# A change to a kernel

A Trainium2 kernel in Tile for eight cores. Each change is traced through the code before it is run; then its result is given, and at the end why.

## The inputs

From the reference program:

~~~python
kernel_name = 'mk_metaformer_d1_conv_nchw256_r4_0c400a'
_drawn_inputs = setup_float32
def setup_float32(seed: int=0):
    np.random.seed(seed)
    _w = jnp.asarray
    def _rec_inputs():
        import jax
        import jax.numpy as jnp
        _gk = jax.random.key(0)
        x = -0.0003957 + 1 * jax.random.normal(jax.random.fold_in(_gk, 1), (16, 64, 56, 56), jnp.float32)
        return x
    x = _rec_inputs()
    def _L0_conv_setup():
        import jax, jax.numpy as jnp
        import numpy as np
        B, C, H, W = (16, 64, 56, 56)
        K = 7
        G = 16
        RR = 4
        CR = C // RR
        EPS = 1e-05
        key = jax.random.key(0)
        ks = jax.random.split(key, 7)
        s1 = 1.0 / np.sqrt(C)
        s2 = 1.0 / np.sqrt(CR)
        return {'x': jax.random.normal(ks[0], (B, C, H, W), jnp.float32), 'w1': jax.random.uniform(ks[1], (CR, C), jnp.float32, -s1, s1), 'b1': jax.random.uniform(ks[2], (CR,), jnp.float32, -s1, s1), 'gamma': jnp.ones((CR,), jnp.float32), 'beta': jnp.zeros((CR,), jnp.float32), 'w2': jax.random.uniform(ks[3], (K * K * G, CR), jnp.float32, -s2, s2), 'b2': jax.random.uniform(ks[4], (K * K * G,), jnp.float32, -s2, s2)}
    _L0_conv_all = _L0_conv_setup()
    _L0_conv_in = {k: v for k, v in _L0_conv_all.items() if k in ('w1', 'b1', 'gamma', 'beta', 'w2', 'b2')}
    del _L0_conv_all
    def _L0_ffn_setup():
        import jax, jax.numpy as jnp
        import numpy as np
        TOP_K = 2
        key = jax.random.key(0)
        ks = jax.random.split(key, 4)
        B, L, D, H, E = (8, 1024, 64, 256, 8)
        s = 0.02
        return {'x': jax.random.normal(ks[0], (B, L, D), jnp.float32), 'Wg': jax.random.normal(ks[1], (D, E), jnp.float32) * s, 'bg': jnp.zeros((E,), jnp.float32), 'W1': jax.random.normal(ks[2], (E, D, H), jnp.float32) * s, 'b1': jnp.zeros((E, H), jnp.float32), 'W2': jax.random.normal(ks[3], (E, H, D), jnp.float32) * s, 'b2': jnp.zeros((E, D), jnp.float32)}
    _L0_ffn_all = _L0_ffn_setup()
    _L0_ffn_in = {k: v for k, v in _L0_ffn_all.items() if k in ('Wg', 'bg', 'W1', 'b1', 'W2', 'b2')}
    del _L0_ffn_all
    return {'x': x, 'L0_conv_w1': _L0_conv_in['w1'], 'L0_conv_b1': _L0_conv_in['b1'], 'L0_conv_gamma': _L0_conv_in['gamma'], 'L0_conv_beta': _L0_conv_in['beta'], 'L0_conv_w2': _L0_conv_in['w2'], 'L0_conv_b2': _L0_conv_in['b2'], 'L0_ffn_Wg': _L0_ffn_in['Wg'], 'L0_ffn_bg': _L0_ffn_in['bg'], 'L0_ffn_W1': _L0_ffn_in['W1'], 'L0_ffn_b1': _L0_ffn_in['b1'], 'L0_ffn_W2': _L0_ffn_in['W2'], 'L0_ffn_b2': _L0_ffn_in['b2']}
def setup_float32(seed=0):
    import zlib
    import numpy as np
    out = dict(_drawn_inputs(seed))
    spreads = {'L0_conv_gamma': (1.0, 0.2),
     'L0_conv_beta': (0.0, 0.1),
     'L0_ffn_bg': (0.0, 0.496),
     'L0_ffn_b1': (0.0, 0.8),
     'L0_ffn_b2': (0.0, 0.368)}
    factors = {'L0_conv_b1': 8.0, 'L0_ffn_Wg': 2.804, 'L0_ffn_W1': 8.0, 'L0_ffn_W2': 7.475}
    for name, (base, spread) in spreads.items():
        noise = np.random.default_rng([zlib.crc32(name.encode()), seed]).standard_normal(out[name].shape)
        drawn = base * np.exp(spread * noise) if base else spread * noise
        out[name] = jnp.asarray(drawn.astype(out[name].dtype))
    for name, factor in factors.items():
        out[name] = (out[name] * factor).astype(out[name].dtype)
    return out
def setup_inputs():
    return {k: jnp.asarray(v).astype(jnp.bfloat16) for k, v in setup_float32(0).items()}
~~~

## The kernel

This version passes the check below.

~~~python
import numpy as np
import concourse.bass as bass
import concourse.tile as tile
from concourse import mybir
BF = mybir.dt.bfloat16
F32 = mybir.dt.float32
HF = mybir.dt.float16
ACT = mybir.ActivationFunctionType
ALU = mybir.AluOpType
AX = mybir.AxisListType
H = W = 56
PX = H * W
NB = 7
TS = 448
STEPS = (4, 8, 8, 8, 8, 8, 8, 4)
NS = len(STEPS)
H0 = [sum(STEPS[:s]) for s in range(NS)]
KK = 17
M7 = 7 * KK
WP = 62
ROW = WP * 128
def input_shard_spec():
    return {"x": (("core_a", "core_b", "hbm"), None, None, None)}
def _consts():
    c = np.zeros((128, 128 + 128 + 64 + 7 + 7 * 91 + 2 * M7 + 16), np.float32)
    o = 0
    blk = np.eye(64) - 1.0 / 64
    c[0:64, 0:64] = blk
    c[64:128, 64:128] = blk
    o = 128
    c[:, o : o + 128] = np.eye(128)
    o = 256
    c[0:64, o : o + 64] = np.eye(64)
    c[64:128, o : o + 64] = np.eye(64)
    o = 320
    for w in range(7):
        c[w * KK : (w + 1) * KK, o + w] = 1.0
    o = 327
    for w in range(7):
        for i in range(7):
            for j in range(7):
                c[i * 7 + j, o + w * 91 + i * 13 + w + j] = 1.0
    o = 327 + 637
    for w in range(7):
        for k in range(KK):
            c[k, o + w * KK + k] = 1.0
    o = 327 + 637 + M7
    for p in range(112):
        h2, wc = divmod(p, 56)
        c[p, o + wc % 7 * KK : o + wc % 7 * KK + KK] = 1.0
        c[p, o + M7 + h2 * 8 + wc // 7] = 1.0
    sel = np.zeros((128, M7), np.float32)
    for w in range(7):
        for v in range(7):
            for k in range(KK):
                sel[w * KK + k, v * KK + k] = 1.0 / 56.0
    return c.astype(np.float16), sel
def kernel(tc: tile.TileContext, ins: dict, outs: list) -> None:
    nc = tc.nc
    x = ins["x"]
    out = outs[0]
    groups = [list(range(8))]
    cnp, selnp = _consts()
    cdram = nc.inline_tensor(cnp, name="k_consts")
    sdram = nc.inline_tensor(selnp, name="k_sel")
    zdram = nc.inline_tensor(np.zeros(8192, np.float16), name="k_zero")
    with (
        tc.tile_pool(name="const", bufs=1) as cp,
        tc.tile_pool(name="big", bufs=1) as bp,
        tc.tile_pool(name="work", bufs=2) as wp,
        tc.tile_pool(name="psum", bufs=1, space=bass.MemoryType.PSUM) as pp,
        tc.tile_pool(name="dram", bufs=1, space=bass.MemoryType.DRAM) as dp,
    ):
        with tc.manual_schedule(engines={mybir.EngineType.PE, mybir.EngineType.Activation, mybir.EngineType.DVE, mybir.EngineType.Pool, mybir.EngineType.SP}):
            V, S, G, P = nc.vector, nc.scalar, nc.gpsimd, nc.tensor
            x_sb = bp.tile([128, PX], BF, name="x_sb")
            xf = x[:, :, :, :].rearrange("i c h w -> (i c) (h w)")
            cst = cp.tile([128, cnp.shape[1]], HF, name="cst")
            S.dma_start(out=cst[:, 0:256], in_=cdram[:, 0:256])
            n = PX // 4
            for q in range(4):
                nc.sync.dma_start(out=x_sb[:, q * n : (q + 1) * n], in_=xf[:, q * n : (q + 1) * n])
            w1t = cp.tile([16, 64], BF, name="w1t")
            S.dma_start(out=w1t[:], in_=ins["L0_conv_w1"][:, :])
            eps_ln = cp.tile([128, 1], F32, name="eps_ln")
            V.memset(eps_ln[:], 1e-6)
            eps_bn = cp.tile([128, 1], F32, name="eps_bn")
            V.memset(eps_bn[:], 1e-5)
            warm = cp.tile([128, 1], F32, name="warm")
            S.activation(warm[:], eps_bn[:], ACT.Sqrt)
            w1m = cp.tile([16, 1], F32, name="w1m")
            w1c = cp.tile([16, 128], HF, name="w1c")
            zt = cp.tile([128, 384], HF, name="zt")
            V.memset(zt[:], 0.0)
            s_w2 = cp.tile([49, 16, KK], BF, name="s_w2")
            sel_f = cp.tile([128, M7], F32, name="sel_f")
            cen = cst[:, 0:128]
            idn = cst[:, 128:256]
            ii = cst[:, 256:320]
            sel7 = cst[:, 320:327]
            selw = cst[0:112, 327 + 637 + M7 : 327 + 637 + 2 * M7]
            msk16 = cst[0:112, 327 + 637 + 2 * M7 : 327 + 637 + 2 * M7 + 16]
            mhalf = cp.tile([128, 8], F32, name="mhalf")
            G.memset(mhalf[:], -0.5)
            wgh = cp.tile([128, 16], HF, name="wgh")
            wglo = cp.tile([128, 16], HF, name="wglo")
            G.memset(wgh[:], 0.0)
            G.memset(wglo[:], 0.0)
            b2bd = cp.tile([16, 128], BF, name="b2bd")
            G.memset(b2bd[:], 0.0)
            w1s = cp.tile([128, 2048], HF, name="w1s")
            w1p = cp.tile([128, 7 * 136], HF, name="w1p")
            V.memset(w1p[:], 0.0)
            tw = cp.tile([128, 16, 128], HF, name="tw")
            V.memset(tw[:], 0.0)
            gb = cp.tile([KK, 2], BF, name="gb")
            V.memset(gb[:, 0:1], 0.0)
            V.memset(gb[:, 1:2], 1.0)
            st = cp.tile([128, 2], F32, name="st")
            V.memset(st[:], 0.0)
            tnt = [cp.tile([128, 4, 2, 64], HF, name=f"tnt{v}") for v in range(2)]
            for v in range(2):
                V.memset(tnt[v][:, :, :, 63:64], 1.0)
            V.tensor_reduce(out=w1m[:], in_=w1t[:], axis=AX.X, op=ALU.add)
            V.tensor_scalar(out=w1m[:], in0=w1m[:], scalar1=1.0 / 64, scalar2=None, op0=ALU.mult)
            V.tensor_tensor(
                out=w1c[:].rearrange("k (i c) -> k i c", i=2), in0=w1t[:].unsqueeze(1).broadcast_to([16, 2, 64]),
                in1=w1m[:].unsqueeze(2).broadcast_to([16, 2, 64]), op=ALU.subtract,
            )
            imt = [bp.tile([128, 8 * 8 * 128], HF, name=f"im{v}") for v in range(2)]
            G.dma_start(out=s_w2[:, :, 0:16], in_=ins["L0_conv_w2"][:, :].rearrange("(t g) k -> t g k", g=16))
            G.dma_start(out=s_w2[:, :, 16:17], in_=ins["L0_conv_b2"][:].rearrange("(t g k) -> t g k", g=16, k=1))
            G.dma_start(out=cst[:, 256:], in_=cdram[:, 256:])
            w1l = cp.tile([128, 2048], BF, name="w1l")
            w1r = cp.tile([128, 2048], BF, name="w1r")
            fw1 = ins["L0_ffn_W1"]
            for i in range(2):
                G.dma_start(
                    out=w1l[64 * i : 64 * i + 64, :].rearrange("c (e h) -> c e h", e=8),
                    in_=fw1[:, :, :].rearrange("e c h -> c e h"),
                )
            last = fw1[:, 63, :]
            G.dma_start(
                out=w1r[:].rearrange("c (e h) -> c e h", e=8),
                in_=bass.AP(last.tensor, last.offset, [[0, 128], [64 * 256, 8], [1, 256]]),
            )
            img_t = dp.tile([WP, WP, 128], HF, name="img_t")
            for a in (0, 59):
                G.dma_start(
                    out=img_t[a : a + 3, :, :].rearrange("w h c -> (w h c)").rearrange("(p f) -> p f", p=128),
                    in_=zt[:, 0:186],
                )
                G.dma_start(out=img_t[3:59, a : a + 3, :].rearrange("w h c -> w (h c)"), in_=zt[0:56, :])
            G.dma_start(out=gb[0:16, 0:1], in_=ins["L0_conv_gamma"][:].rearrange("(k o) -> k o", o=1))
            G.dma_start(out=gb[0:16, 1:2], in_=ins["L0_conv_beta"][:].rearrange("(k o) -> k o", o=1))
            G.dma_start(out=sel_f[:], in_=sdram[:, :])
            wgl = cp.tile([128, 2, 8], BF, name="wgl")
            wgd = cp.tile([128, 8], F32, name="wgd")
            w2s = cp.tile([128, 16, 64], BF, name="w2s")
            G.tensor_tensor(out=w1s[:], in0=w1l[:], in1=w1r[:], op=ALU.subtract)
            xnt = bp.tile([112, 28, 128], HF, name="xnt")
            ss = wp.tile([112, 56], F32, name="ssx", bufs=1)
            sd = wp.tile([112, 56], F32, name="sdx", bufs=1)
            rs = wp.tile([112, 56], F32, name="rsx", bufs=1)
            def center(b, t):
                for j in range(4):
                    q = 4 * b + j
                    P.matmul(t[:112, j * 128 : (j + 1) * 128], x_sb[:, q * 112 : (q + 1) * 112], cen, start=True, stop=True)
                return t[:112, :]
            def hpair():
                t = pp.tile([128, 2, 512], F32, name="cx", tag="h", bufs=2)
                return [t[:, 0, :], t[:, 1, :]]
            def rstd(f):
                S.activation(sd[:, f], ss[:, f], ACT.Sqrt, bias=eps_ln[:112, :], scale=1.0 / 64)
                V.reciprocal(rs[:, f], sd[:, f])
            def normalize(b, t):
                V.tensor_tensor(
                    out=xnt[:, 4 * b : 4 * b + 4, :].rearrange("p j (i c) -> p (j i) c", i=2),
                    in0=t.rearrange("p (g c) -> p g c", c=64),
                    in1=rs[:, 8 * b : 8 * b + 8].unsqueeze(2).broadcast_to([112, 8, 64]),
                    op=ALU.mult,
                )
            def put_img(b0, b1, eng=nc.sync):
                for h2 in range(2):
                    eng.dma_start(
                        out=img_t[3:59, 3 + 8 * b0 + h2 : 3 + 8 * b1 + h2 - 1 : 2, :],
                        in_=xnt[56 * h2 : 56 * h2 + 56, 4 * b0 : 4 * b1, :],
                    )
            def load_im(s, engines=(nc.sync,)):
                rb, h0 = STEPS[s], H0[s]
                im = imt[s % 2]
                for wb in range(8):
                    src = img_t[7 * wb : 7 * wb + 13, h0 : h0 + rb + 6, :]
                    engines[wb % len(engines)].dma_start(
                        out=im[0:91, wb * rb * 128 : (wb + 1) * rb * 128],
                        in_=bass.AP(src.tensor, src.offset, [[128, 7], [ROW, 13], [1, rb * 128]]),
                    )
            for b0, nb, tag in ((0, 2, "h"), (2, 2, "h"), (4, 1, "y"), (5, 1, "y"), (6, 1, "w")):
                if nb == 2:
                    t = pp.tile([128, 2, 512], F32, name="cx", tag="h", bufs=2)
                else:
                    t = pp.tile([128, 1, 512], F32, name="cx1", tag=tag, bufs=2 if tag == "y" else 1)
                for v in range(nb):
                    center(b0 + v, t[:, v, :])
                sq = wp.tile([112, 2, 512], BF, name="sq", bufs=2)
                S.activation(sq[:, 0:nb, :], t[:112, 0:nb, :], ACT.Square)
                V.tensor_reduce(
                    out=ss[:, 8 * b0 : 8 * (b0 + nb)], in_=sq[:, 0:nb, :].rearrange("p b (g c) -> p (b g) c", c=64),
                    axis=AX.X, op=ALU.add,
                )
                if b0 == 0:
                    psw = pp.tile([128, 512], F32, name="psw", tag="m", bufs=1)
                    P.matmul(psw[:, 0:16], w1c[:], idn[0:16, 0:16], start=True, stop=True)
                    V.tensor_copy(
                        w1p[:].rearrange("p (w f) -> p w f", f=136)[:, :, 0:16],
                        psw[:, 0:16].unsqueeze(1).broadcast_to([128, 7, 16]),
                    )
                if b0 == 2:
                    rstd(slice(0, 16))
                    c2 = hpair()
                    t0 = center(0, c2[0])
                    t1 = center(1, c2[1])
                    normalize(0, t0)
                    put_img(0, 1)
            normalize(1, t1)
            put_img(1, 2)
            rstd(slice(16, 56))
            raw = [pp.tile([128, 512], F32, name=f"raw{i}", tag="y", bufs=2) for i in range(2)]
            for w in range(7):
                for i in range(2):
                    P.matmul(
                        raw[i][:M7, 0:TS], w1p[64 * i : 64 * i + 64, w * M7 : (w + 1) * M7],
                        x_sb[64 * i : 64 * i + 64, w : w + 447 * 7 + 1 : 7], start=w == 0, stop=w == 6,
                    )
            load_im(0)
            rexp, rrep, rr, rawsb = [], [], [], []
            for i in range(2):
                a = wp.tile([112, 28, 16], HF, name="rexp")
                V.tensor_tensor(
                    out=a[:], in0=rs[:, i:56:2].unsqueeze(2).broadcast_to([112, 28, 16]),
                    in1=msk16.unsqueeze(1).broadcast_to([112, 28, 16]), op=ALU.mult,
                )
                rexp.append(a)
            for i in range(2):
                a = cp.tile([128, TS], F32, name=f"rawsb{i}")
                S.copy(a[:M7, :], raw[i][:M7, 0:TS])
                rawsb.append(a)
                t = pp.tile([128, 512], F32, name="rrep", tag=("w", "m")[i], bufs=1)
                P.matmul(t[:M7, 0:TS], selw, rexp[i][:].rearrange("p q f -> p (q f)"), start=True, stop=True)
                rrep.append(t)
            for w in range(7):
                ps = pp.tile([128, 512], F32, name="ps_tw", tag="y", bufs=2)
                P.matmul(
                    ps[:91, 0 : 16 * KK], cst[0:49, 327 + w * 91 : 327 + (w + 1) * 91],
                    s_w2[:].rearrange("t g k -> t (g k)"), start=True, stop=True,
                )
                S.copy(tw[0:91, :, w * KK : (w + 1) * KK], ps[:91, 0 : 16 * KK].rearrange("p (g k) -> p g k", g=16))
            bns = cp.tile([128, 2, 6], F32, name="bns")
            for i in range(2):
                V.tensor_tensor(out=rawsb[i][:M7, :], in0=rawsb[i][:M7, :], in1=rrep[i][:M7, 0:TS], op=ALU.mult)
                V.bn_stats(bns[:M7, i, :], rawsb[i][:M7, :])
            mv = cp.tile([128, 2], F32, name="mv")
            V.bn_aggr(mv[:M7, :], bns[:M7, :, :])
            V.tensor_copy(st[:M7, 0:1], mv[:M7, 0:1])
            V.scalar_tensor_tensor(
                out=st[:M7, 1:2], in0=mv[:M7, 0:1], scalar=mv[:M7, 0:1], in1=mv[:M7, 1:2], op0=ALU.mult, op1=ALU.add
            )
            stall = cp.tile([128, 8, 2], F32, name="stall")
            with tc.collective(replica_groups=groups, shared_outs=[stall[:]], sems=1) as cc:
                (recv,) = cc.sems
                inc = cc.remote_dma_broadcast_einops(stall[:], st[:], remote_sem=recv, repeat="R p f -> S p R f")
                cc.wait_inc(recv, inc, acquire=[stall[:]])
            psg = pp.tile([128, 512], F32, name="ps_gb", tag="y", bufs=2)
            P.matmul(psg[:M7, 0:2], cst[0:KK, 327 + 637 : 327 + 637 + M7], gb[:], start=True, stop=True)
            gbr = cp.tile([128, 2], F32, name="gbr")
            V.tensor_copy(gbr[:M7, :], psg[:M7, 0:2])
            load_im(1, (nc.gpsimd, nc.sync))
            c2 = hpair()
            for b in (2, 3):
                normalize(b, center(b, c2[b % 2]))
            wg = ins["L0_ffn_Wg"]
            for i in range(2):
                G.dma_start(out=wgl[64 * i : 64 * i + 64, 0, :], in_=wg[:, :])
            wgrow = wg[63, :]
            G.dma_start(out=wgl[:, 1, :], in_=bass.AP(wgrow.tensor, wgrow.offset, [[0, 128], [1, 8]]))
            for i in range(2):
                G.dma_start(
                    out=w1s[64 * i + 63 : 64 * i + 64, :],
                    in_=ins["L0_ffn_b1"][:, :].rearrange("(o e) h -> o (e h)", o=1),
                )
            for i in range(2):
                G.dma_start(out=b2bd[8 * i : 8 * i + 8, 64 * i : 64 * i + 64], in_=ins["L0_ffn_b2"][:, :])
            for v in range(2):
                z = zdram[0:1]
                G.dma_start(out=imt[v][91:128, :], in_=bass.AP(z.tensor, z.offset, [[0, 37], [1, 8192]]))
            G.dma_start(out=w2s[:], in_=ins["L0_ffn_W2"][:, :, :].rearrange("e (a p) c -> p (e a) c", a=2))
            G.tensor_tensor(out=wgd[:], in0=wgl[:, 0, :], in1=wgl[:, 1, :], op=ALU.subtract)
            for i in range(2):
                p = slice(64 * i, 64 * i + 64)
                f = slice(8 * i, 8 * i + 8)
                G.tensor_copy(wgh[p, f], wgd[p, :])
                G.tensor_tensor(out=wglo[p, f], in0=wgd[p, :], in1=wgh[p, f], op=ALU.subtract)
            for i in range(2):
                G.dma_start(
                    out=wgh[64 * i + 63 : 64 * i + 64, 8 * i : 8 * i + 8],
                    in_=ins["L0_ffn_bg"][:].rearrange("(o e) -> o e", o=1),
                )
            psn = pp.tile([128, 512], F32, name="ps_st", tag="m", bufs=1)
            P.matmul(psn[:M7, 0:16], sel_f[:M7, :], stall[:M7].rearrange("p r f -> p (r f)"), start=True, stop=True)
            bnp = cp.tile([128, 8], F32, name="bnp")
            nv, sdb, rsd, sca, nms, shf = (bnp[:M7, j : j + 1] for j in range(6))
            tot = bnp[:M7, 6:8]
            V.tensor_reduce(out=tot, in_=psn[:M7, 0:16].rearrange("p (r f) -> p f r", f=2), axis=AX.X, op=ALU.add)
            V.scalar_tensor_tensor(out=nv, in0=tot[:, 0:1], scalar=tot[:, 0:1], in1=tot[:, 1:2], op0=ALU.mult, op1=ALU.subtract)
            V.tensor_scalar(out=nv, in0=nv, scalar1=0.0, scalar2=None, op0=ALU.min)
            S.activation(sdb, nv, ACT.Sqrt, bias=eps_bn[:M7, :], scale=-1.0)
            c2 = hpair()
            normalize(4, center(4, c2[0]))
            put_img(2, 5, S)
            V.reciprocal(rsd, sdb)
            V.tensor_tensor(out=sca, in0=gbr[:M7, 0:1], in1=rsd, op=ALU.mult)
            V.tensor_tensor(out=nms, in0=tot[:, 0:1], in1=sca, op=ALU.mult)
            V.tensor_tensor(out=shf, in0=gbr[:M7, 1:2], in1=nms, op=ALU.subtract)
            r_sb = bp.tile([128, 2, TS], F32, name="r_sb")
            for s0 in (0, 1, NS - 1):
                rb = STEPS[s0]
                n = NS - 2 if s0 == 1 else 1
                for i in range(2):
                    f = slice(8 * H0[s0], 8 * (H0[s0] + n * rb))
                    S.activation(
                        r_sb[:M7, i, f].rearrange("p (s w h) -> p s w h", w=8, h=rb),
                        rawsb[i][:M7, f].rearrange("p (s h w) -> p s w h", w=8, h=rb),
                        ACT.Relu, bias=shf, scale=sca,
                    )
            normalize(5, center(5, c2[1]))
            normalize(6, center(6, hpair()[0]))
            put_img(5, 7)
            S.activation(warm[:], eps_bn[:], ACT.Gelu)
            prods, x2s, tns, wts, wbcs, gtss, hss = {}, {}, {}, {}, {}, {}, {}
            def conv(s, j):
                rb = STEPS[s]
                if j == 0:
                    prods[s] = wp.tile([M7, 64, 128], HF, name="prod", bufs=2)
                nc_ = 64 // rb
                i, cb = divmod(j, rb)
                imv = imt[s % 2][:, 0 : 8 * rb * 128].rearrange("p (a c) -> p a c", c=128)
                rv = r_sb[:M7, i, 8 * H0[s] : 8 * (H0[s] + rb)]
                if s < 2:
                    if j % 2 == 1:
                        return
                    y = pp.tile([128, 2, 512], F32, name="yy", tag="h", bufs=2)
                    nb, kr = 2, 91
                else:
                    y = pp.tile([128, 1, 512], F32, name="y", tag="y", bufs=2)
                    nb, kr = 1, 128
                for v in range(nb):
                    yv = y[:, v, :].rearrange("p (a c) -> p a c", c=nc_)
                    for gi in range(nc_ // 4):
                        c0 = nc_ * (cb + v) + 4 * gi
                        P.matmul(
                            yv[:, :, 4 * gi : 4 * gi + 4], tw[0:kr, c0 // 4, :],
                            imv[0:kr, :, 64 * i + c0 : 64 * i + c0 + 4],
                            start=True, stop=True,
                        )
                c0 = 64 * i + nc_ * cb
                ov = prods[s][:, 0 : 8 * rb, c0 : c0 + nb * nc_].rearrange("p a (v c) -> p v a c", v=nb)
                in0 = y[:M7, :, :].rearrange("p v (a c) -> p v a c", c=nc_)
                in1 = rv.unsqueeze(1).unsqueeze(3).broadcast_to([M7, nb, 8 * rb, nc_])
                if (s, j) in ((1, 4), (1, 10)):
                    yt = wp.tile([M7, 2, 512], HF, name="yt", bufs=1)
                    S.copy(yt[:], y[:M7, :, :])
                    in0 = yt[:].rearrange("p v (a c) -> p v a c", c=nc_)
                    G.tensor_tensor(out=ov, in0=in0, in1=in1, op=ALU.mult)
                else:
                    V.tensor_tensor(out=ov, in0=in0, in1=in1, op=ALU.mult)
            chunks = {8: (0, 128, 256, 320), 4: (0, 96)}
            ln = {}
            def combine(s, part):
                rb = STEPS[s]
                if part == 0:
                    ln["px2"] = pp.tile([128, 512], F32, name="px2", tag="m", bufs=1)
                    P.matmul(ln["px2"][:, 0 : W * rb], idn, x_sb[:, W * H0[s] : W * (H0[s] + rb)], start=True, stop=False)
                px2 = ln["px2"]
                for wb in range(4 * part, 4 * part + 4):
                    for h in range(rb):
                        P.matmul(
                            px2[:, h * W + wb * 7 : h * W + wb * 7 + 7], prods[s][:, wb * rb + h, :], sel7[:M7, :],
                            start=False, stop=wb == 7 and h == rb - 1,
                        )
            def evac(on_dve, out, in_):
                if on_dve:
                    V.tensor_copy(out, in_)
                else:
                    S.copy(out, in_)
            def x2_copy(s):
                n = W * STEPS[s]
                x2s[s] = wp.tile([128, TS], HF, name="x2", bufs=4)
                evac(s == NS - 1, x2s[s][:, 0:n], ln["px2"][:, 0:n])
            def ln_center(s):
                pc = ln["pc"] = pp.tile([128, 512], F32, name="pc", tag="m", bufs=1)
                for j, o in enumerate(chunks[STEPS[s]]):
                    P.matmul(pc[:, j * 128 : (j + 1) * 128], x2s[s][:, o : o + 128], cen, start=True, stop=True)
            def ln_square(s):
                sq = ln["sq"] = wp.tile([128, 512], F32, name="sq2", bufs=1)
                n = 64 * STEPS[s]
                S.activation(sq[:, 0:n], ln["pc"][:, 0:n], ACT.Square)
            def ln_stats(s):
                ss = wp.tile([128, 8], F32, name="ss")
                n = STEPS[s]
                V.tensor_reduce(
                    out=ss[:, 0:n], in_=ln["sq"][:, 0 : 64 * n].rearrange("p (g c) -> p g c", c=64), axis=AX.X, op=ALU.add
                )
                ve = wp.tile([128, 8], F32, name="ve")
                V.tensor_scalar(out=ve[:, 0:n], in0=ss[:, 0:n], scalar1=1.0 / 64, scalar2=1e-5, op0=ALU.mult, op1=ALU.add)
                ln["rs"] = wp.tile([128, 8], F32, name="rs")
                G.tensor_tensor(out=ln["rs"][:, 0:n], in0=ve[:, 0:n], in1=mhalf[:, 0:n], op=ALU.pow)
            def ln_apply(s):
                tt = tnt[s % 2]
                n = STEPS[s]
                V.tensor_tensor(
                    out=tt[:].rearrange("p j i c -> p (j i) c")[:, 0:n, 0:63],
                    in0=ln["pc"][:].rearrange("p (g c) -> p g c", c=64)[:, 0:n, 0:63],
                    in1=ln["rs"][:, 0:n].unsqueeze(2).broadcast_to([128, n, 63]),
                    op=ALU.mult,
                )
            def ln_back(s):
                tt = tnt[s % 2]
                ptn = ln["ptn"] = pp.tile([128, 512], F32, name="ptn", tag="m", bufs=1)
                for j, o in enumerate(chunks[STEPS[s]]):
                    P.matmul(
                        ptn[:, o : o + 128], tt[:, j, :, :].rearrange("p i c -> p (i c)"), idn,
                        start=True, stop=True,
                    )
            def tn_copy(s):
                tns[s] = wp.tile([128, TS], HF, name="tn", bufs=2)
                n = W * STEPS[s]
                evac(s == NS - 1, tns[s][:, 0:n], ln["ptn"][:, 0:n])
            def gates_mm(s):
                pg = ln["pg"] = pp.tile([128, 512], F32, name="pg", tag="w", bufs=1)
                for j, o in enumerate(chunks[STEPS[s]]):
                    for v, wt in enumerate((wgh, wglo)):
                        P.matmul(
                            pg[:, j * 16 : (j + 1) * 16], tns[s][:, o : o + 128], wt[:],
                            start=v == 0, stop=v == 1,
                        )
            def gtile(s, name, dt=F32, e=8):
                return wp.tile([128, 8, e], dt, name=name)[:, 0 : STEPS[s], :]
            def gates_k(s):
                n = STEPS[s]
                g = ln["g"] = gtile(s, "g")
                V.tensor_copy(g, ln["pg"][:, 0 : 8 * n].rearrange("p (g e) -> p g e", e=8))
            def gates_a(s):
                n = STEPS[s]
                g = ln["g"]
                m1 = ln["m1"] = gtile(s, "m1", e=1)
                V.tensor_reduce(out=m1.rearrange("p g o -> p (g o)"), in_=g, axis=AX.X, op=ALU.max)
                msk = ln["msk"] = gtile(s, "msk")
                V.tensor_tensor(out=msk, in0=g, in1=m1.broadcast_to([128, n, 8]), op=ALU.is_equal)
            def gates_b(s):
                n = STEPS[s]
                g = ln["g"]
                g2 = gtile(s, "g2")
                V.scalar_tensor_tensor(out=g2, in0=ln["msk"], scalar=-1e30, in1=g, op0=ALU.mult, op1=ALU.add)
                m2 = ln["m2"] = gtile(s, "m2", e=1)
                V.tensor_reduce(out=m2.rearrange("p g o -> p (g o)"), in_=g2, axis=AX.X, op=ALU.max)
                sl = ln["sl"] = gtile(s, "sl")
                V.tensor_tensor(out=sl, in0=g, in1=m2.broadcast_to([128, n, 8]), op=ALU.is_ge)
                dm = ln["dm"] = gtile(s, "dm", e=1)
                G.tensor_tensor(out=dm, in0=ln["m1"], in1=m2, op=ALU.subtract)
            def gates_c(s):
                n = STEPS[s]
                th = gtile(s, "th", e=1)
                S.activation(th, ln["dm"], ACT.Tanh, scale=0.5)
                lo = gtile(s, "lo", e=1)
                G.tensor_scalar(out=lo, in0=th, scalar1=-0.5, scalar2=0.5, op0=ALU.mult, op1=ALU.add)
                msk, sl = ln["msk"], ln["sl"]
                G.tensor_tensor(out=msk, in0=msk, in1=th.broadcast_to([128, n, 8]), op=ALU.mult)
                G.tensor_tensor(out=sl, in0=sl, in1=lo.broadcast_to([128, n, 8]), op=ALU.mult)
                wd = ln["wd"] = gtile(s, "wd", HF)
                G.tensor_tensor(out=wd, in0=sl, in1=msk, op=ALU.add)
            def gates_t(s):
                pw = ln["pw"] = pp.tile([128, 512], F32, name="pw", tag="w" if s >= NS - 2 else "y", bufs=1 if s >= NS - 2 else 2)
                for j, o in enumerate(chunks[STEPS[s]]):
                    P.matmul(
                        pw[:16, o : o + 128], ln["wd"][:, 2 * j : 2 * j + 2, :].rearrange("p i e -> p (i e)"),
                        idn, start=True, stop=True,
                    )
            def gates_w(s):
                n = W * STEPS[s]
                wt = wts[s] = wp.tile([16, TS], HF, name="wt", bufs=4)
                evac(s >= NS - 2, wt[:, 0:n], ln["pw"][:16, 0:n])
                wdr = dp.tile([16, n], HF, name=f"wdr{s}")
                nc.sync.dma_start(out=wdr[:], in_=wt[:, 0:n])
                wbc = wbcs[s] = wp.tile([128, 4, 2, TS], HF, name="wbc", bufs=2)
                for i in range(2):
                    for par in range(2):
                        base = wdr[8 * i + par : 8 * i + par + 7, :]
                        nc.sync.dma_start(
                            out=wbc[64 * par : 64 * par + 64, :, i, 0:n],
                            in_=bass.AP(base.tensor, base.offset, [[0, 64], [2 * n, 4], [1, n]]),
                        )
            def up_mm(s, j):
                n = W * STEPS[s]
                m = TS // n
                ph = pp.tile([128, 2, 512], F32, name="ph", tag="h", bufs=2)
                for u in range(m):
                    c0 = (j * m + u) * 128
                    for i in range(2):
                        P.matmul(
                            ph[:, i, u * n : u * n + n], w1s[64 * i : 64 * i + 64, c0 : c0 + 128],
                            tns[s][64 * i : 64 * i + 64, 0:n], start=True, stop=True,
                        )
                hss[s, j] = ph
            def gelu(s, j):
                n = W * STEPS[s]
                m = TS // n
                hh = wp.tile([128, 2, TS], HF, name="hh", bufs=15)
                S.activation(hh[:], hss[s, j][:, :, 0:TS], ACT.Gelu)
                for u in range(m):
                    hss[s, j * m + u, "h"] = hh[:, :, u * n : u * n + n]
            def down(s, p, i):
                n = W * STEPS[s]
                if i == 0:
                    gtss[s, p] = wp.tile([128, 2, TS], HF, name="gt", bufs=6)
                elif n < TS:
                    return
                py = pp.tile([128, 512], F32, name="py", tag="y", bufs=2) if s >= NS - 3 else pp.tile([128, 512], F32, name="py", tag="w", bufs=1)
                ims_ = (i,) if n == TS else (0, 1)
                for v, im in enumerate(ims_):
                    for ch in range(2):
                        for par in range(2):
                            P.matmul(
                                py[64 * par : 64 * par + 64, v * n : v * n + n], w2s[:, (2 * p + par) * 2 + ch, :],
                                hss[s, 4 * p + 2 * par + ch, "h"][:, im, :], start=ch == 0, stop=ch == 1,
                            )
                V.tensor_tensor(
                    out=gtss[s, p][:, ims_[0] : ims_[-1] + 1, 0:n],
                    in0=py[:, 0:TS].rearrange("p (v n) -> p v n", n=n),
                    in1=wbcs[s][:, p, ims_[0] : ims_[-1] + 1, 0:n], op=ALU.mult,
                )
            def pair_sum(s, q):
                n = W * STEPS[s]
                a, b = gtss[s, 2 * q], gtss[s, 2 * q + 1]
                G.tensor_tensor(out=b[:, :, 0:n], in0=a[:, :, 0:n], in1=b[:, :, 0:n], op=ALU.add)
            evs = {}
            def acc(s, first, ps):
                n = W * STEPS[s]
                if first:
                    tag = "w" if s in (NS - 4, NS - 1) else "m"
                    pa = ln["pa", s] = pp.tile([128, 512], F32, name="pa", tag=tag, bufs=1)
                    P.matmul(pa[:, 0:n], idn, x2s[s][:, 0:n], start=True, stop=False)
                    P.matmul(pa[:, 0:n], b2bd[:], wts[s][:, 0:n], start=False, stop=False)
                pa = ln["pa", s]
                for p in ps:
                    for i in range(2):
                        P.matmul(pa[64 * i : 64 * i + 64, 0:n], ii, gtss[s, p][:, i, 0:n], start=False, stop=p == 3)
            def emit(s):
                n = W * STEPS[s]
                ot = wp.tile([128, TS], BF, name="ot", bufs=2)[:, 0:n]
                evac(s >= NS - 3, ot, ln["pa", s][:, 0:n])
                if s < NS - 2:
                    evt = wp.tile([128, 8 * TS], BF, name="ev", bufs=2)[:, 0 : 8 * n]
                else:
                    o = (s - NS + 2) * 8 * TS
                    evt = imt[0][:, o : o + 8 * n].bitcast(BF)
                ev = evs[s] = evt.rearrange("p (r f) -> p r f", f=n)
                with tc.collective(replica_groups=groups, shared_outs=[ev], sems=1) as cc:
                    (recv,) = cc.sems
                    inc = cc.remote_dma_broadcast_einops(ev, ot, remote_sem=recv, repeat="R p f -> S p R f")
                    cc.wait_inc(recv, inc, acquire=[ev])
            def store(s):
                nc.sync.dma_start(
                    out=out[:, :, H0[s] : H0[s] + STEPS[s], :].rearrange("(r i) c h w -> (i c) r (h w)", i=2), in_=evs[s]
                )
            ev_at = {}
            def at(g, ph, fn, *args):
                ev_at.setdefault((g, ph), []).append((fn, args))
            C, F, E = [], [], []
            g = 0
            for s in range(NS):
                C.append(g)
                g += STEPS[s]
                E.append(g)
            lnorm = dict(comb=((0, "b"), (1, "b")), x2=(1, "z"), cen=(2, "b"), sq=(2, "z"), st=(2, "z"), ap=(4, "z"), bk=(5, "y"), tn=(6, "m"), gm=(7, "b"), gk=(7, "e"), ga=(7, "e"), gb=(7, "z"), gc=(8, "m"), gt=(9, "b2"), gw=(9, "z"))
            lfast = dict(comb=((0, "z"), (0, "z")), x2=(0, "z"), cen=(1, "b"), sq=(1, "z"), st=(1, "z"), ap=(2, "z"), bk=(4, "b"), tn=(4, "m"), gm=(5, "b"), gk=(5, "e"), ga=(5, "z"), gb=(5, "z"), gc=(6, "m"), gt=(7, "b"), gw=(7, "e"))
            lsix = dict(lnorm, gt=(9, "a"), gw=(9, "e"))
            chain = dict(x2=x2_copy, cen=ln_center, sq=ln_square, st=ln_stats, ap=ln_apply, bk=ln_back, tn=tn_copy, gm=gates_mm, gk=gates_k, ga=gates_a, gb=gates_b, gc=gates_c, gt=gates_t, gw=gates_w)
            units = {}
            for s in range(NS):
                t, e = (lfast, E[s] + 2) if s == NS - 1 else (lsix if s == NS - 2 else lnorm, E[s])
                for part in range(2):
                    o, ph = t["comb"][part]
                    at(e + o, ph, combine, s, part)
                for k, fn in chain.items():
                    at(e + t[k][0], t[k][1], fn, s)
                f = E[s] + 8 if s < NS - 1 else E[s - 1] + 16
                F.append(f)
                nu = 2 * STEPS[s]
                per = 1 if s == 0 else 2
                for u in range(nu):
                    units.setdefault(f + u // per, []).append((s, u))
                for d in range(8):
                    if s < NS - 3:
                        gd = f + 5 + d
                    elif s == NS - 3:
                        gd = f + (5, 5, 6, 6, 7, 8, 9, 9)[d]
                    elif s == NS - 2:
                        gd = f + 5 + d // 2
                    else:
                        gd = f + 1 + d // 2
                    at(gd, "c", down, s, d // 2, d % 2)
                if s < NS - 2:
                    at(f + (9 if s < NS - 3 else 6), "z", pair_sum, s, 0)
                    at(f + (13 if s < NS - 3 else 9), "z", pair_sum, s, 1)
                if s < NS - 3:
                    ga = f + 15
                    at(ga, "y" if s == NS - 4 else "c", acc, s, True, (1, 3))
                    at(*((ga, "z") if s < NS - 4 else (ga + 1, "m")), emit, s)
                    at(ga + 5, "s", store, s)
                elif s == NS - 3:
                    at(f + 11, "y", acc, s, True, (1, 3))
                    at(f + 12, "z", emit, s)
                    at(f + 18, "s", store, s)
                elif s == NS - 2:
                    at(f + 8, "c", acc, s, True, (0, 1))
                    at(f + 9, "c", acc, s, False, (2, 3))
                    at(f + 9, "c", emit, s)
                    at(f + 14, "s", store, s)
                else:
                    at(f + 2, "y", acc, s, True, (0,))
                    at(f + 3, "y", acc, s, False, (1,))
                    at(f + 5, "c", acc, s, False, (2, 3))
                    at(f + 5, "c", emit, s)
                    at(f + 10, "s", store, s)
                for j in range(nu):
                    at(C[s] + j // 2, "k", conv, s, j)
                if s >= 2:
                    at(C[s - 1], "s", load_im, s)
            end = max(g for g, _ in ev_at)
            for g in range(end + 1):
                def run(ph):
                    for fn, args in ev_at.get((g, ph), ()):
                        fn(*args)
                for ph in ("a", "d", "k", "b", "b2", "e", "c", "s"):
                    run(ph)
                us = units.get(g, [])
                for n, u in enumerate(us):
                    if n == 1:
                        run("m")
                    gelu(*u)
                if len(us) < 2:
                    run("m")
                for u in units.get(g + 1, []):
                    up_mm(*u)
                run("y")
                run("z")
~~~

## The check

Each version is built for the chip and then run in the instruction-level simulator with its race detector on. The run must end, and the outputs must be finite and agree with the reference within bounds. A version can fail by a data race, a semaphore race, a deadlock, NaN or inf, wrong values, a read of memory that it has not written, or a refusal by the build. The simulator fills memory that was never written with NaN and refuses most reads of bytes that still belong to an earlier tile. Tile gives a tile its slot at its first write; tiles of one tag take their slots in the order in which the code first writes them, while other ready work may be reordered; a deadlock over slots is found when the kernel is built.

## Change 1, to the kernel above

~~~diff
--- before.py
+++ after.py
@@ -603,7 +603,7 @@
                     if s < NS - 3:
                         gd = f + 5 + d
                     elif s == NS - 3:
-                        gd = f + (5, 5, 6, 6, 7, 8, 9, 9)[d]
+                        gd = f + (5, 5, 6, 7, 8, 8, 9, 9)[d]
                     elif s == NS - 2:
                         gd = f + 5 + d // 2
                     else:
@@ -622,9 +622,9 @@
                     at(f + 12, "z", emit, s)
                     at(f + 18, "s", store, s)
                 elif s == NS - 2:
-                    at(f + 8, "c", acc, s, True, (0, 1))
-                    at(f + 9, "c", acc, s, False, (2, 3))
-                    at(f + 9, "c", emit, s)
+                    at(f + 8, "y", acc, s, True, (0, 1))
+                    at(f + 9, "y", acc, s, False, (2, 3))
+                    at(f + 9, "y", emit, s)
                     at(f + 14, "s", store, s)
                 else:
                     at(f + 2, "y", acc, s, True, (0,))
~~~

### Trace

1. Hunk 1 changes the delay tuple for `s == NS - 3` (s = 5), where `at(gd, "c", down, s, d // 2, d % 2)` is queued. It touches `gt` tiles (tag of 6 slots), `py` (PSUM tag y, 2 slots) and the reads of `hh` and `wbc`. Hunk 2 moves both `acc` calls and `emit` of s = 6 from phase "c" to phase "y". It touches `pa` (tag m, 1 slot), the gt reads of s = 6, and the broadcast into `imt[0]`.

2. Schedule numbers. `STEPS` gives E = 4, 12, 20, 28, 36, 44, 52, 56. F = E + 8 up to s = 6, so F[5] = 52 and F[6] = 60; F[7] = E[6] + 16 = 68. Within one g the order is a, d, k, b, b2, e, c, s, then gelu with m, then up_mm, then y, then z.

3. Hunk 1, inputs of `down`. The old steps for d = 0..7 were 57, 57, 58, 58, 59, 60, 61, 61. The new ones are 57, 57, 58, 59, 60, 60, 61, 61. `down` for p reads `hss[5, 4p .. 4p+3, "h"]`; gelu emits units 2k and 2k+1 at g = 52 + k. Thus p = 0 is ready after 53, p = 1 after 55, p = 2 after 57 and p = 3 after 59. Every new step lies later, so these inputs exist.

4. Hunk 1, readers of the result. Does anything consume gt of p = 1 before its second half exists? For s = 5, n = 448 = TS, so each call writes one image: `ims_ = (i,)`, into `gtss[s, p][:, ims_[0] : ims_[-1] + 1, 0:n]`. d = 2 (p = 1, i = 0) allocates the tile and writes half 0 at (58, "c"). d = 3 (p = 1, i = 1) writes half 1, now at (59, "c").

5. The reader is `at(f + (9 if s < NS - 3 else 6), "z", pair_sum, s, 0)`. For s = 5 this is (58, "z"), unchanged. Its body reads `b[:, :, 0:n]` with b = `gtss[5, 1]`, both halves, and writes the sum back to b. Before the change d = 3 was at (58, "c"), ahead of "z". After it, the read of `b[:, 1, :]` is issued a whole g before the write of that half. Dependencies follow traced order, so the later write cannot be made to precede this read; Tile will only order the write after it.

6. What lies in those bytes? gt tiles come in order 4s + p, so `gtss[5, 1]` is number 21. With 6 slots it likely follows number 15, `gtss[3, 3]`; that tile was written over both halves with n = 448. Only half 0 has been rewritten by the new tile. Half 1 therefore still belongs to an earlier tile, and the simulator refuses such a read. Were it allowed, the later `down` would overwrite the sum and image 1 would lose the p = 0 contribution, since `acc` at 63 uses only p = 1 and 3.

7. The second pair, `pair_sum(5, 1)` at (61, "z"), reads p = 2 and 3. Their writes are at 60, 60, 61 and 61 in "c", all earlier. That pair is sound.

8. Hunk 2, s = 6. The downs run at 65, 65, 66, 66, 67, 67, 68, 68 in "c". `acc` of (0, 1) at (68, "y") and (2, 3) at (69, "y") follow all of them. At (69, "y") the list holds acc before emit, so `stop=p == 3` precedes the evacuation. `pa` of s = 6 takes tag m at 68; the previous m tile, `pa` of s = 5, is allocated at (63, "y") and evacuated at (64, "z").

9. Could hunk 2 close a slot cycle? The s = 7 downs begin at (69, "c") with gt number 28, six after number 22 (used up at 63). Number 30 at 71 succeeds `gtss[6, 0]`, read at 68. `pa` of s = 7 takes tag w at (70, "y"). `store` of s = 6 at 74 follows emit at 69. No wait points backwards.

10. Could hunk 1 close one at build? Tag y allocations keep their sequence of downs, and `down` d = 3 merely waits for GpSimd's pair_sum, which waits for d = 2. That is a chain, not a cycle.

11. Ranking: the read in step 5 occurs on every schedule and precedes any comparison of outputs. The forecast is a refused read of the half of `gtss[5, 1]` that the new tile has not yet written; wrong values would come only after it.

Verdict before the run: it reads memory that it has not written, or goes out of bounds (chance of passing: 2 in 100).

### Result

The version read memory that it had not written, or went out of bounds.

~~~text
concourse.bass_interp.WorkerFailure: Worker process crashed during simulation: 1 (exit code 1), 2 (exit code 1), 3 (exit code 1), 4 (exit code 1), 5 (exit code 1), 6 (exit code 1), 7 (exit code 1), 8 (exit code 1)
Worker 1 raised RuntimeError: Attempt to read data for sbuf tensor gt_2546 (id: 290) accessed memory that's potentially conflicting with
- gt_2118 (line 524, id: 241)
(The other workers' errors are in this exception's `raised`, and on stderr.)
~~~

## Trying a fix

Steps 5 and 6 found this fault: the read of gt_2546 is likely `pair_sum(5, 0)` reading `gtss[5, 1]`, and gt_2118 is likely `gtss[3, 3]`, six tiles earlier. The repair must put that sum after both halves are written, keeping the new `down` steps.

~~~diff
--- before.py
+++ after.py
@@ -611,5 +611,5 @@
                     at(gd, "c", down, s, d // 2, d % 2)
                 if s < NS - 2:
-                    at(f + (9 if s < NS - 3 else 6), "z", pair_sum, s, 0)
+                    at(f + (9 if s < NS - 3 else 7), "z", pair_sum, s, 0)
                     at(f + (13 if s < NS - 3 else 9), "z", pair_sum, s, 1)
                 if s < NS - 3:
~~~

The first sum of s = 5 moves to (59, "z"), after the second half of p = 1 at (59, "c") and well before `acc` at (63, "y"). The gt slot of p = 0 is next needed at 67, so no slot cycle arises. On Pool the sum precedes the s = 7 statistics at (59, "z") and depends only on earlier downs. The moved `acc` and `emit` of s = 6 keep their order; a hidden fault there is the remaining risk, and looks small. Chance of passing: 94 in 100.

The patched version passed the check.

The run confirms `else 7` together with the moved `down`, `acc` and `emit` calls, though not on a chip. The patch cures the fault: both images of p = 1 are written before the sum reads them. It gives up one step of room, four steps instead of five before `acc` at 63, and no part of the change. The second sum, at 61, needs no mending. Hunk 2 was never tested alone.

## Why change 1 failed

The deciding rule comes from the check: most reads of bytes that still belong to an earlier tile are refused, and this one was. Dependencies follow traced order, so a later write is never put before such a read. What protected these lines before the change was only the phase order within step 58: both halves of p = 1 were traced in "c", the sum in "z".

A chip would be harmed: stale bytes enter the sum, then the late `down` overwrites image 1, and that image loses p = 0.

The trace in hindsight. The forecast was right. Step 5 decided it, by setting the unchanged `pair_sum` at (58, "z") against d = 3 at (59, "c"); step 6 found the stale half and its likely old owner.

Step 9 holds one false number: "number 22 (used up at 63)". Tile 22 is `gtss[5, 2]`; its last reader is `pair_sum(5, 1)` at (61, "z"), since `acc` at 63 reads only p = 1 and 3, tiles 21 and 23. The conclusion there stands.

No second fault showed. The patched version keeps the moved `acc` and `emit` of s = 6 and passes, which agrees with steps 8 and 9. That the failing version's build finished and the simulator reached a read bears out step 10.

To carry over. When a tile is filled by several calls and one of them is moved later in a hand-written schedule, list every reader of the bytes that this call writes, in part or in whole, and check that each reader that needs the new values is still traced after the moved write.
